# A change to a kernel

A Trainium2 kernel in raw Bass. Each change is traced through the code before it is run; then its result is given, and at the end why.

## The inputs

From the reference program:

~~~python
kernel_name = 'mk_vit_tower_d1_tok_img768_r4_592249'
~~~

The reference program's inputs, by name, type and shape:

~~~text
x: float32 [8, 3, 64, 64]
L0_tok_W0: float32 [64, 48]
L0_tok_b0: float32 [64]
L0_tok_W1: float32 [64, 192]
L0_tok_b1: float32 [64]
L0_tok_W2: float32 [64, 768]
L0_tok_b2: float32 [64]
L0_tok_Wf: float32 [192, 192]
L0_tok_bf: float32 [192]
L0_tok_idx0: int32 [4096]
L0_tok_idx1: int32 [1024]
L0_tok_idx2: int32 [256]
L0_attn_W_qkv: float32 [192, 576]
L0_attn_W_out: float32 [192, 192]
L0_attn_b_out: float32 [192]
L0_ffn_norm_scale: float32 [192]
L0_ffn_gate_w: float32 [16, 192]
L0_ffn_gate_b: float32 [16]
L0_ffn_mlp1_w: float32 [16, 768, 192]
L0_ffn_mlp1_b: float32 [16, 768]
L0_ffn_mlp2_w: float32 [16, 192, 384]
L0_ffn_mlp2_b: float32 [16, 192]
~~~

## The kernel

This version passes the check below. Parts that the changes do not touch are left out, as marked.

~~~python
import numpy as np
import concourse.bass as bass
from concourse import mybir
from contextlib import ExitStack
F32 = mybir.dt.float32
F16 = mybir.dt.float16
I32 = mybir.dt.int32
U32 = mybir.dt.uint32
ALU = mybir.AluOpType
ACT = mybir.ActivationFunctionType
AX = mybir.AxisListType
P = 128
NB, NTOK, D = 8, 256, 192
NT = NB * NTOK // P
ROWS = NB * NTOK
D1 = D - P
EMB, GP, CH = 64, 16, 3
HD = 16
NH, NH0 = D // HD, P // HD
HW = HD + 1
ND0 = NH0 * HW
NDW = NH * HW
QW = 2 * P
NE, TOPK, HID = 16, 4, 384
QT = ROWS // P
# ... lines 26 to 37 stand in the diff
SQ = 2.0 ** 9
LN_EPS, RMS_EPS, ATT_EPS = 1e-5, 1e-5, 1e-6
LIMIT, ALPHA = 7.0, 1.702
# ... lines 41 to 70 stand in the diff
        WA = sb("WA", [P, 2 * (QW + 2 * D) + 2 * D])
# ... lines 72 to 74 left out
        GW = sb("GW", [P, 2, NE])
# ... lines 76 to 82 stand in the diff
        mark = [0]
        def carve(shape, dt=F32, parts=P):
            n = 1
            for k in shape:
                n *= k
            words = n if dt != F16 else n // 2
            a = mark[0]
            mark[0] += words
            assert mark[0] <= RW, mark[0]
            v = R[0:parts, a:a + words]
            if dt != F32:
                v = v.bitcast(dt)
            if len(shape) == 1:
                return v
            names = "abcde"[:len(shape)]
            return v.rearrange("p (" + " ".join(names) + ") -> p " + " ".join(names),
                               **{names[k]: shape[k] for k in range(len(shape))})
# ... lines 100 to 134 left out
            return G1w, raw_c15, raw_d15
# ... lines 136 to 142 stand in the diff
        tail = mark[0]
        hnT = carve([2, 3, 256], F16)
        ek, rk, phk = carve([2, D]), carve([2, D]), carve([2, 2, D])
        vx = carve([2, 2, NDW])
# ... lines 147 to 179 stand in the diff
        bank = [pairs[(k + 1) // 2 % 4][:, (k + 1) % 2, :] for k in range(8)]
# ... lines 181 to 187 left out
        s_aw = sem("s_attention_weights_loaded")
        s_raw = [sem(f"s_expert_loaded{e}") for e in range(NE)]
        s_dup = sem("s_high_tails_doubled")
# ... lines 191 to 193 left out
        s_ms = sem("s_constants_set")
        s_h = sem("s_h_matmul"); s_he = sem("s_h_copied")
        s_dv = sem("s_vector_chain")
        s_hn = sem("s_hn"); s_hh = sem("s_hn_high"); s_hr = sem("s_hn_rows"); s_hnt = sem("s_hn_transposed"); s_hnte = sem("s_hnT_copied")
        s_kv = sem("s_kv"); s_q = sem("s_q"); s_ke = sem("s_k_parts"); s_qe = sem("s_q_parts")
        s_phk = sem("s_phi_k"); s_phq = sem("s_phi_q")
# ... lines 200 to 216 stand in the diff
        s_fin = sem("s_final")
        block = ctx.enter_context(nc.Block())
        def wait(eng, s, v):
# ... lines 220 to 225 stand in the diff
            sp.dma_start(C32[:, :], c32).then_inc(s_c, 16)
            sp.dma_start(C16[:, :], c16).then_inc(s_c, 16)
            sp.dma_start(srow_raw[:, :], sraw).then_inc(s_c, 16)
# ... lines 229 to 238 left out
            sp.dma_start(GB[:, :], gb).then_inc(s_aw, 16)
            sp.dma_start(WO[:, 0, :], wo[0:P, :]).then_inc(s_aw, 16)
            sp.dma_start(WO[0:D1 + 1, 1, :], wo[P:D + 1, :]).then_inc(s_aw, 16)
            load_expert(NE - 3)
            load_expert(NE - 2)
# ... lines 244 to 292 stand in the diff
            po.wait_ge(s_z, 1)
            po.memset(CT1[D1:D1 + 1, :], 1.0).then_inc(s_ms, 1)
            po.wait_ge(s_ms, 1)
            po.wait_ge(s_idx, 16)
            def take(dst, src, col, s):
                po.indirect_dma_start(out=dst, out_offset=None, in_=src,
                                      in_offset=bass.IndirectOffsetOnAxis(ap=idx_sb[:, col:col + 1], axis=0)).then_inc(s, 16)
# ... lines 300 to 303 left out
            for k in range(2):
# ... lines 305 to 360 stand in the diff
            po.wait_ge(s_fin, 16)
        chain = {}
        def link(eng, ins):
            chain["n"] = chain.get("n", 0) + 1
            ins.then_inc(s_dv, 1)
            eng.wait_ge(s_dv, chain["n"])
        @block.vector
        def _(ve):
# ... lines 369 to 430 left out
            ve.scalar_tensor_tensor(out=GS16[0:D1, 3, :], in0=GS[0:D1, 1, :], scalar=SQ, in1=GS16[0:D1, 2, :],
                                    op0=ALU.mult, op1=ALU.subtract).then_inc(s_al, 1)
# ... lines 433 to 435 left out
            copy_x0(1)
# ... lines 437 to 449 stand in the diff
                    ve.wait_ge(s_he, t // 2 + 1)
                    ins = ve.bn_stats(bst[:, t, :], h_all[:, t, :])
                link(ve, ins)
                for t in range(t0, t1):
# ... lines 454 to 460 stand in the diff
                for j in range(2):
# ... lines 462 to 500 left out
            def second_statistics(b):
# ... lines 502 to 507 left out
                ve.wait_ge(s_h2, b + 1)
# ... lines 509 to 514 stand in the diff
                wait(ve, s_th, b)
                for j in range(2):
                    ins = ve.tensor_scalar(tp[:, j, :], h_all[:, 2 * b + j, :], mv2[:, 2 * b + j, 0:1],
                                           rr[:, p, 1, j:j + 1], ALU.subtract, ALU.mult)
# ... lines 519 to 525 stand in the diff
                ve.wait_ge(s_ga, b + 1)
                ve.scalar_tensor_tensor(out=g_all[:, 2 * b:2 * b + 2, :],
                                        in0=bank[7][:, 384:416].rearrange("p (t e) -> p t e", t=2), scalar=1.0 / SQ,
                                        in1=GB[:, :].rearrange("p (t e) -> p t e", t=1).broadcast_to([P, 2, NE]),
                                        op0=ALU.mult, op1=ALU.add).then_inc(s_gc, 1)
            full = [P, 2, TOPK, NE]
            def choose(b):
# ... lines 533 to 543 left out
                link(ve, ve.tensor_tensor(oh[:, p], iota16.rearrange("p (a k e) -> p a k e", a=1, k=1).broadcast_to(full),
                                          ixf[:, :, :].rearrange("p t (k e) -> p t k e", e=1).broadcast_to(full), ALU.is_equal))
# ... lines 546 to 551 stand in the diff
                link(ve, ve.tensor_reduce(es[:, :], ew[:, p, :, :], AX.X, ALU.add))
                link(ve, ve.reciprocal(es[:, :], es[:, :]))
                link(ve, ve.scalar_tensor_tensor(out=ew[:, p, :, :], in0=ew[:, p, :, :], scalar=1.0 / (SA * S2),
                                                 in1=es[:, :].rearrange("p (t k) -> p t k", k=1).broadcast_to([P, 2, TOPK]),
# ... lines 556 to 602 stand in the diff
                if s + 2 < NB:
# ... lines 604 to 609 left out
                divide(s)
# ... lines 611 to 617 stand in the diff
                if s >= 2:
# ... lines 619 to 622 left out
                    choose(s - 2)
# ... lines 624 to 650 stand in the diff
            link(ve, ve.tensor_copy(cnt[:, 1, :], cnt_i))
            link(ve, ve.tensor_tensor_scan(cnt[:, 2, :], ones16[:, 0:NE], cnt[:, 1, :], 0.0, ALU.mult, ALU.add))
# ... lines 653 to 673 stand in the diff
# ... lines 674 to 697 left out
        def _(ac):
# ... lines 699 to 746 left out
            ac.activation(GS16[:, 2, :], GS[:, 1, :], ACT.Copy, scale=SQ).then_inc(s_ah, 1)
            high(13)
            high(14)
# ... lines 750 to 762 stand in the diff
                wait(ac, s_hnt, b - 1)
                ac.activation(hr[:, p, :, 0:D], hn, ACT.Copy).then_inc(s_hh, 1)
# ... lines 765 to 785 left out
            def copy_attT(b):
                ac.wait_ge(s_att_t, b + 1)
                wait(ac, s_o, b)
                ac.activation(attT[:, 0, :], bank[6][:, 0:256], ACT.Copy)
                ac.activation(attT[0:D1, 1, :], bank[6][0:D1, 256:512], ACT.Copy).then_inc(s_att, 1)
# ... lines 791 to 799 stand in the diff
                wait(ac, s_ga, b - 1)
                ac.activation(tpT[:, p, :, :].rearrange("p c n -> p (c n)"), tptb, ACT.Copy).then_inc(s_tpte, 1)
            def base(b):
# ... lines 803 to 806 left out
                ins.then_inc(s_base, 1)
# ... lines 808 to 824 stand in the diff
# ... lines 825 to 830 left out
# ... lines 831 to 852 stand in the diff
                ac.wait_ge(s_tr, t + 1)
                ac.activation(Ct[:, p, :, :], trs[p][:, 0:384].rearrange("p (c t) -> p c t", c=3), ACT.Copy)
                ac.activation(Cb[0:D1, p, :], trs[p][0:D1, 128:256], ACT.Copy).then_inc(s_tc, 1)
            def sigmoid(t):
                p = t % 2
                ac.wait_ge(s_l1, t + 1)
                ac.activation(sg[:, p, :], bank[1 + 2 * p][:, 0:HID], ACT.Sigmoid, scale=ALPHA / S1).then_inc(s_sg, 1)
            def high_half(t):
                p = t % 2
# ... lines 862 to 868 stand in the diff
                ac.activation(yv[:, t % 4, :], bank[5][:, 0:D], ACT.Copy,
                              scale=Gr32[:, t % RING, bass.ds(e + D, 1)]).then_inc(s_y, 1)
# ... lines 871 to 880 left out
        def _(pe):
# ... lines 882 to 915 left out
            for k in range(2):
                pe.wait_ge(s_by, 3 + k)
                for q in range(2):
# ... lines 919 to 925 left out
# ... lines 926 to 932 stand in the diff
                for j in range(2):
                    t = slice(P * (2 * b + j), P * (2 * b + j + 1))
                    o = bank[4 + b % 4][:, D * j:D * (j + 1)]
# ... lines 936 to 945 stand in the diff
                wait(pe, s_hnte, b)
# ... lines 947 to 951 left out
            def tp_transposes(b):
                p = b % 2
                pe.wait_ge(s_row, b + 1)
                wait(pe, s_gc, b)
# ... lines 956 to 962 stand in the diff
                pe.wait_ge(s_hnte, b + 1)
                wait(pe, s_ke, b)
# ... lines 965 to 985 left out
            def state(b):
# ... lines 987 to 993 stand in the diff
                    mm(a, phk[:, p, j, 0:P], vx[:, p, j, 0:ND0], start=False, stop=j == 1)
# ... lines 995 to 1039 left out
            def keep_busy(n):
                for _ in range(n):
                    mm(bank[1], ident16, W2s[:, 0, 0, 0:512], start=True, stop=True)
            def ranks(b):
# ... lines 1044 to 1051 left out
                mm(o[:, NE:2 * NE], ones16, Mx[:, 2 * b, :], start=False, stop=True).then_inc(s_rp, 1)
            def counts():
                pe.wait_ge(s_mr, NB)
                pe.wait_ge(s_ma, 2 * NB - 1)
                pe.wait_ge(s_ru, NB - 1)
# ... lines 1057 to 1073 stand in the diff
# ... lines 1074 to 1077 left out
                    tp_transposes(s - 2)
# ... lines 1079 to 1086 stand in the diff
                if s >= 2:
# ... lines 1088 to 1091 left out
            project(NB - 1)
# ... lines 1093 to 1120 stand in the diff
                pe.wait_ge(s_gr[t % RING], 16 * (t // RING + 1))
                wait(pe, s_tc, t - 1)
                for c in range(3):
# ... lines 1124 to 1130 stand in the diff
                e = experts[t]
                pe.wait_ge(s_tc, t + 1)
                wait(pe, s_u, t - 1)
# ... lines 1134 to 1172 left out
def kernel(x, L0_tok_W0, L0_tok_b0, L0_tok_W1, L0_tok_b1, L0_tok_W2, L0_tok_b2, L0_tok_Wf, L0_tok_bf,
# ... lines 1174 to 1185 left out
# ... lines 1186 to 1192 stand in the diff
# ... lines 1193 to 1208 left out
    sraw = _np.stack([ns[0:P], _np.concatenate([tail, one[0, D1:]]),
# ... lines 1210 to 1232 stand in the diff
    m1c = _np.concatenate([m1[:, P:D], b1[:, None], b1[:, None], pat, b2r, b2r], axis=1)
# ... lines 1234 to 1242 left out
    p1 = _np.tile(interpolation(64), (2, 1))
    m16 = interpolation(16)
# ... lines 1245 to 1254 stand in the diff
           for k, v in arrays.items()}
# ... lines 1256 to 1259 left out
~~~

## The check

Each version is built for the chip and then run in the instruction-level simulator with its race detector on. The run must end, and the outputs must be finite and agree with the reference within bounds. A version can fail by a data race, a semaphore race, a deadlock, NaN or inf, wrong values, a read of memory that it has not written, or a refusal by the build. The simulator fills memory that was never written with NaN and refuses most reads of bytes that still belong to an earlier tile.

## Change 1, to the kernel above

~~~diff
--- before.py
+++ after.py
@@ -26,12 +26,11 @@
 TILES = ROWS * TOPK // P + NE - 1
 STEPS = TILES
 RING = 8
-AHEAD = 6
-TAB = STEPS + 1
 ROWC = D1 + 5
-CAP = 2048
+CAP = ROWS + P
 HC = HID // P
-ROWT = D + D + 2 * NE
+ROWW = D + NE + 2
+BUFS = 4
 S1 = 2.0 ** 9
 S2 = 2.0 ** 9
 SA = 2.0 ** 9
@@ -41,30 +40,29 @@
 SIGMAX = float(1.0 / (1.0 + np.exp(-np.float64(LIMIT * ALPHA))))
 MAGIC = 1597463007.0
 def build(nc, x0, x1, x2, idx, w0t, w1t, w2t, wft, bcol, wqk, wo, gw, gb, m1a, m1c, m2, sraw,
-          c32, c16, p1, p2, out):
+          c32, c16, p1, p2, pads, out):
     with ExitStack() as ctx:
         def sb(name, shape, dt=F32):
             return ctx.enter_context(nc.sbuf_tensor(name, shape, dt))
         def sem(name):
             return ctx.enter_context(nc.semaphore(name))
-        t_dram = nc.dram_tensor("t_dram", [ROWS + P, ROWT // 2], F32, kind="Internal").ap()
+        xs = nc.dram_tensor("xs", [NE * CAP + P, ROWW], F32, kind="Internal").ap()
         acc_odd = nc.dram_tensor("acc_odd", [ROWS + P, D], F32, kind="Internal").ap()
         W1s = sb("W1s", [P, NE, 4, 2 * HID], F16)
         W2s = sb("W2s", [P, NE, 2, HC * D], F16)
-        C32 = sb("C32", [P, 128 + ND0 + 16 + 2 + NT + NE + 1])
-        C16 = sb("C16", [P, 128 * 3 + 256 + ND0 + 2 * NE + P], F16)
+        C32 = sb("C32", [P, 128 + ND0 + 16 + 2 + NE])
+        C16 = sb("C16", [P, 128 * 3 + ND0 + 2 * NE + P], F16)
         srow_raw = sb("srow_raw", [P, 4])
         srow = sb("srow", [P, 3])
         ident, bmask = C32[:, 0:128], C32[:, 128:128 + ND0]
         c0 = 128 + ND0
-        iota16, pcol, pcol_pad, idv = (C32[:, c0:c0 + NE], C32[:, c0 + 16:c0 + 17], C32[:, c0 + 17:c0 + 18],
-                                       C32[:, c0 + 18:c0 + 18 + NT])
-        emask, jcol = C32[:, c0 + 18 + NT:c0 + 18 + NT + NE], C32[:, c0 + 18 + NT + NE:c0 + 19 + NT + NE]
-        ident16, ustrict, ones16, iota256 = C16[:, 0:128], C16[:, 128:256], C16[:, 256:384], C16[:, 384:640]
-        den16 = C16[:, 640:640 + ND0]
-        base16 = C16[:, 640 + ND0:640 + ND0 + 2 * NE]
-        bcol16 = C16[0:ROWC, 640 + ND0 + 2 * NE:640 + ND0 + 2 * NE + P]
-        idx_sb = sb("idx_sb", [P, 42], I32)
+        iota16, pcol, offcol, capb = (C32[:, c0:c0 + NE], C32[:, c0 + 16:c0 + 17], C32[:, c0 + 17:c0 + 18],
+                                      C32[:, c0 + 18:c0 + 18 + NE])
+        ident16, ustrict, ones16 = C16[:, 0:128], C16[:, 128:256], C16[:, 256:384]
+        den16 = C16[:, 384:384 + ND0]
+        base16 = C16[:, 384 + ND0:384 + ND0 + 2 * NE]
+        bcol16 = C16[0:ROWC, 384 + ND0 + 2 * NE:384 + ND0 + 2 * NE + P]
+        idx_sb = sb("idx_sb", [P, 42 + NT], I32)
         WF0 = sb("WF0", [P, D])
         WF1 = sb("WF1", [D1 + 1, D])
         BC = sb("BC", [P, 2])
@@ -76,7 +74,7 @@
         GS = sb("GS", [P, 2, NE])
         GS16 = sb("GS16", [P, 4, NE], F16)
         GB = sb("GB", [P, NE])
-        lz = sb("lz", [P, 208])
+        lz = sb("lz", [P, D])
         h_all = sb("h_all", [P, NT, D])
         RW = 11136
         R = sb("R", [P, RW])
@@ -136,7 +134,7 @@
         mark[0] = 0
         bst, mv, mv2 = carve([NT, 6]), carve([NT, 2]), carve([NT, 2])
         rs1, ve1 = carve([NT]), carve([NT])
-        nw = carve([3, NT])
+        nw = carve([NT])
         vv, rr = carve([2, 2, 2]), carve([2, 2, 2])
         nw2 = carve([2, 3, 4])
         hn, hr = carve([2, D]), carve([2, 2, 2 * D], F16)
@@ -147,33 +145,29 @@
         eq, rq, phq = carve([2 * 256]), carve([2 * 256]), carve([2, 256])
         kvm = carve([NDW])
         assert mark[0] <= RW - 2 * ROWS
-        rows32 = carve([2, 2, D])
-        rows = rows32.rearrange("p s t n -> p (s t n)").bitcast(F16).rearrange("p (s t n) -> p s t n", s=2, t=2)
+        rowb = carve([BUFS, 2, ROWW])
+        rows = rowb.rearrange("p s t n -> p (s t n)").bitcast(F16).rearrange("p (s t n) -> p s t n", s=BUFS, t=2)
         att, zz = carve([2, D]), carve([2, 2 * NH])
         attT = carve([2, 256])
         tp = carve([2, D])
-        tpT = carve([2, 3, 256], F16)
         g_all = carve([NT, NE])
-        Boh = WA[:, 0:1024].bitcast(F16).rearrange("p (n c) -> p n c", n=8)
+        tpT = WA[:, 0:768].bitcast(F16).rearrange("p (s c n) -> p s c n", s=2, c=3)
         oh = WA[:, 1024:1280].rearrange("p (s t k e) -> p s t k e", s=2, t=2, k=TOPK)
-        Aoh = carve([8, P], F16)
         mx8, ix8 = carve([2, 8]), carve([2, 8], U32)
         ixf, ew, es = carve([2, TOPK]), carve([2, 2, TOPK]), carve([2])
-        ohw, combs = carve([2, TOPK, NE]), carve([2, 2, NE])
+        ohw = carve([2, TOPK, NE])
         Mx, Mall = carve([NT, NE], F16), carve([NB, NE], F16)
-        sl_i, sl, slf = carve([3, 8], I32), carve([2, 8], F16), carve([8])
-        Lsum = carve([2 * P])
+        sl_i = carve([BUFS, 8], I32)
         mark[0] = tail
-        cnt_i, cnt, tt_e = carve([NE], I32), carve([5, NE]), carve([4])
-        Sel, lpad, LiT = carve([2, TAB], F16), carve([TAB]), carve([2 * P], F16)
+        cnt_i, cnt, tt_e = carve([NE], I32), carve([6, NE]), carve([6])
         mark[0] = 4 * D
         Ct, Cb = carve([2, 3, P], F16), carve([2, P], F16, parts=67)
         sg, lin, uu, av = (carve([2, HID]) for _ in range(4))
         ah, al = carve([2, HID], F16), carve([2, HID], F16)
         yv = carve([4, D])
-        Li = sb("Li", [P, TAB], I32)
-        tab = sb("tab", [1, P], I32)
-        Grw = carve([RING * ROWT // 2])
+        tab = sb("tab", [1, 2, P], I32)
+        prow = sb("prow", [1, NE], I32)
+        Grw = carve([RING * ROWW])
         Gr = Grw.bitcast(F16).rearrange("p (s n) -> p s n", s=RING)
         Gr32 = Grw.rearrange("p (s n) -> p s n", s=RING)
         pairs = [ctx.enter_context(nc.psum_tensor(f"pair{k}", [P, 2, 512], F32)) for k in range(4)]
@@ -200,17 +194,17 @@
         s_stt = sem("s_state"); s_kvm = sem("s_state_masked"); s_nd = sem("s_num_den"); s_atr = sem("s_att_rows"); s_att_t = sem("s_att_transposed")
         s_att = sem("s_attT_copied"); s_o = sem("s_attention_out"); s_h2 = sem("s_h2")
         s_tp = sem("s_tp"); s_th = sem("s_high_rows"); s_tpt = sem("s_tp_transposed"); s_tpte = sem("s_tpT_copied")
-        s_ga = sem("s_gate"); s_row = sem("s_rows_ready"); s_rowd = [sem(f"s_rows_stored{k}") for k in range(2)]
+        s_ga = sem("s_gate"); s_row = sem("s_rows_ready")
         s_z = sem("s_zero_rows"); s_zd = sem("s_zeros_stored")
-        s_mv = sem("s_second_statistics"); s_rr = sem("s_second_roots"); s_po = sem("s_gpsimd_chain")
+        s_mv = sem("s_second_statistics"); s_rr = sem("s_second_roots")
         s_gs = sem("s_gate_weights_scaled"); s_gc = sem("s_gates_copied"); s_ah = sem("s_attention_weights_high"); s_al = sem("s_attention_weights_low")
-        s_nx = sem("s_top_negated"); s_ex = sem("s_top_exp"); s_cb = sem("s_comb_ready"); s_cbd = [sem(f"s_comb_stored{k}") for k in range(2)]
+        s_nx = sem("s_top_negated"); s_ex = sem("s_top_exp"); s_cb = sem("s_comb_ready")
         s_mr = sem("s_members"); s_ma = sem("s_members_summed"); s_rp = sem("s_rank"); s_ru = sem("s_rank_used"); s_sl = sem("s_slots")
-        s_oha = sem("s_onehot_tile"); s_ohs = sem("s_onehot_scaled"); s_ohb = sem("s_onehot_row"); s_ohu = sem("s_onehot_used")
-        s_sel = sem("s_selection"); s_la = sem("s_list_added"); s_li = sem("s_list_selected")
+        s_idr = sem("s_row_numbers"); s_sct = [sem(f"s_rows_scattered{k}") for k in range(BUFS)]
+        s_cn = sem("s_counts"); s_pr = sem("s_pad_starts"); s_pad = sem("s_pads_stored")
         s_base = sem("s_base"); s_based = sem("s_base_stored")
         s_tabt = sem("s_table_columns"); s_tabp = sem("s_table_row"); s_tab = sem("s_table_ready")
-        s_gr = [sem(f"s_tile_gathered{k}") for k in range(RING)]
+        s_gr = [sem(f"s_tile_loaded{k}") for k in range(RING)]
         s_tr = sem("s_tile_transposed"); s_tc = sem("s_tile_copied"); s_l1 = sem("s_hidden"); s_sg = sem("s_sigmoid")
         s_lin = sem("s_linear_clipped"); s_u = sem("s_gated"); s_a = sem("s_a"); s_at = sem("s_a_transposed"); s_ahi = sem("s_a_high"); s_alo = sem("s_a_low")
         s_l2 = sem("s_y"); s_y = sem("s_y_weighted"); s_sc = [sem(f"s_scattered{k}") for k in range(2)]
@@ -220,6 +214,11 @@
             if v > 0:
                 eng.wait_ge(s, v)
         NCONST = 3 * 16
+        def store_pads(eng, experts):
+            eng.wait_ge(s_pr, 1)
+            for e in experts:
+                a = eng.value_load(prow[0:1, e:e + 1], min_val=0, max_val=NE * CAP - P)
+                eng.dma_start(xs[bass.ds(a, P), :], pads).then_inc(s_pad, 16)
         @block.sync
         def _(sp):
             sp.dma_start(idx_sb[:, :], idx).then_inc(s_idx, 16)
@@ -244,49 +243,27 @@
             sp.wait_ge(s_by, 2)
             sp.wait_ge(s_x, 6)
             load_expert(NE - 1)
+            sp.wait_ge(s_lo, NE)
+            sp.dma_start(W1s[D1:P, :, 2, :], W1s[0:D1, :, 2, :]).then_inc(s_dup, 16)
             sp.wait_ge(s_z, 1)
             for t in range(NT + 1):
-                sp.dma_start(acc_odd[t * P:(t + 1) * P, :], lz[:, 0:D]).then_inc(s_zd, 16)
-            sp.dma_start(out[ROWS:ROWS + P, :], lz[:, 0:D]).then_inc(s_zd, 16)
-            sp.dma_start(t_dram[ROWS:ROWS + P, :], lz[:, 0:ROWT // 2]).then_inc(s_zd, 16)
-            sp.wait_ge(s_lo, NE)
-            sp.dma_start(W1s[D1:P, :, 2, :], W1s[0:D1, :, 2, :]).then_inc(s_dup, 16)
-            tv = t_dram[0:ROWS, :].rearrange("(t p) n -> p t n", p=P)
+                sp.dma_start(acc_odd[t * P:(t + 1) * P, :], lz[:, :]).then_inc(s_zd, 16)
+            sp.dma_start(out[ROWS:ROWS + P, :], lz[:, :]).then_inc(s_zd, 16)
+            sp.dma_start(xs[NE * CAP:NE * CAP + P, :], pads).then_inc(s_pad, 16)
             ov = out[0:ROWS, :].rearrange("(t p) n -> p t n", p=P)
-            for b in range(NB + 1):
-                if b < NB:
-                    sp.wait_ge(s_row, b + 1)
-                    sp.dma_start(tv[:, 2 * b:2 * b + 2, 0:D], rows32[:, b % 2, :, :]).then_inc(s_rowd[b % 2], 16)
-                    sp.wait_ge(s_base, b + 1)
-                    sp.dma_start(ov[:, 2 * b:2 * b + 2, :], h_all[:, 2 * b:2 * b + 2, :]).then_inc(s_based, 16)
-                if b >= 1:
-                    c = b - 1
-                    sp.wait_ge(s_cb, c + 1)
-                    sp.dma_start(tv[:, 2 * c:2 * c + 2, D:D + NE], combs[:, c % 2, :, :]).then_inc(s_cbd[c % 2], 16)
-        def roots(eng, b, then):
-            p = b % 2
-            var, mean = mv2[:, 2 * b:2 * b + 2, 1], mv2[:, 2 * b:2 * b + 2, 0]
-            f = "p a t -> p (a t)"
-            y, v = rr[:, p, :, :].rearrange(f), vv[:, p, :, :].rearrange(f)
-            s0, s1, s2 = nw2[:, p, 0, :], nw2[:, p, 1, :], nw2[:, p, 2, :]
-            then(eng.tensor_scalar(vv[:, p, 0, :], var, LN_EPS, None, ALU.add))
-            then(eng.tensor_scalar(s0[:, 0:2], vv[:, p, 0, :], RMS_EPS, None, ALU.mult))
-            then(eng.tensor_tensor(vv[:, p, 1, :], s0[:, 0:2], var, ALU.add))
-            then(eng.tensor_scalar(y.bitcast(I32), v.bitcast(I32), -0.5, MAGIC, ALU.mult, ALU.add))
-            for _ in range(3):
-                then(eng.tensor_tensor(s0, y, y, ALU.mult))
-                then(eng.tensor_tensor(s1, s0, v, ALU.mult))
-                then(eng.tensor_scalar(s2, s1, -0.5, 1.5, ALU.mult, ALU.add))
-                then(eng.tensor_tensor(y, y, s2, ALU.mult))
-            then(eng.tensor_tensor(s0[:, 0:2], mean, rr[:, p, 0, :], ALU.mult))
-            eng.tensor_scalar(s1[:, 0:2], s0[:, 0:2], -1.0, None, ALU.mult)
-            eng.tensor_scalar(s2[:, 0:2], rr[:, p, 0, :], 1.0, None, ALU.add).then_inc(s_rr, 1)
-        def onehot_row(eng, b):
-            eng.wait_ge(s_sl, b + 1)
-            wait(eng, s_ohu, b)
-            for n in range(8):
-                ins = eng.tensor_scalar(Boh[:, n, :], iota256, slf[:, n:n + 1], None, ALU.is_equal)
-            ins.then_inc(s_ohb, 1)
+            for b in range(NB):
+                sp.wait_ge(s_base, b + 1)
+                sp.dma_start(ov[:, 2 * b:2 * b + 2, :], h_all[:, 2 * b:2 * b + 2, :]).then_inc(s_based, 16)
+            store_pads(sp, range(0, NE // 2))
+            sp.wait_ge(s_tab, 1)
+            sp.wait_ge(s_pad, 16 * (NE + 1))
+            for k in range(BUFS):
+                sp.wait_ge(s_sct[k], 16 * 8 * NB // BUFS)
+            for t in range(STEPS):
+                off = sp.value_load(tab[0:1, 1, t:t + 1], min_val=0, max_val=NE * CAP)
+                if t >= RING:
+                    sp.wait_ge(s_sc[t % 2], 16 * ((t - RING) // 2 + 1))
+                sp.dma_start(Gr32[:, t % RING, :], xs[bass.ds(off, P), :]).then_inc(s_gr[t % RING], 16)
         @block.gpsimd
         def _(po):
             po.memset(lz[:, :], 0.0).then_inc(s_z, 1)
@@ -305,56 +282,37 @@
                 for j in range(16):
                     q = 16 * k + j
                     take(G0w[:, 24 * q:24 * (q + 1)], x0, q, s_g0[k])
-            po.wait_ge(s_he, NB)
+            po.wait_ge(s_h, 1)
+            po.wait_ge(s_lo, NE)
             po.memset(vx[:, :, :, :], 1.0).then_inc(s_ms, 1)
             po.wait_ge(s_ms, 2)
+            po.wait_ge(s_h, NB)
             po.memset(attT[D1:D1 + 1, 1, :], 1.0).then_inc(s_ms, 1)
             po.wait_ge(s_ms, 3)
             po.memset(Mall[:, 0, :], 0.0).then_inc(s_ma, 1)
-            def members(b):
-                po.wait_ge(s_mr, b + 1)
-                po.wait_ge(s_ma, 2 * b + 1)
-                po.tensor_tensor(Mall[:, b + 1, :], Mall[:, b, :], Mx[:, 2 * b, :], ALU.add).then_inc(s_ma, 1)
-                po.wait_ge(s_ma, 2 * b + 2)
-                po.tensor_tensor(Mall[:, b + 1, :], Mall[:, b + 1, :], Mx[:, 2 * b + 1, :], ALU.add).then_inc(s_ma, 1)
-            links = [0]
-            def then(ins):
-                links[0] += 1
-                ins.then_inc(s_po, 1)
-                po.wait_ge(s_po, links[0])
-            for s in range(1, NB + 1):
-                b = s - 1
-                po.wait_ge(s_mv, b + 1)
-                wait(po, s_row, b - 1)
-                wait(po, s_base, b - 1)
-                roots(po, b, then)
-                if s >= 3:
-                    members(s - 3)
-                    onehot_row(po, s - 3)
-            members(NB - 2)
-            onehot_row(po, NB - 2)
+            for b in range(NB):
+                q = b % BUFS
+                po.wait_ge(s_sl, b + 1)
+                po.tensor_copy(rowb[:, q, :, D + NE:D + NE + 1].bitcast(I32),
+                               idx_sb[:, 42 + 2 * b:42 + 2 * b + 2].rearrange("p (t n) -> p t n", n=1)).then_inc(s_idr, 1)
+                po.wait_ge(s_idr, b + 1)
+                for j in range(2):
+                    for k in range(TOPK):
+                        n = TOPK * j + k
+                        po.indirect_dma_start(out=xs, out_offset=bass.IndirectOffsetOnAxis(ap=sl_i[:, q, n:n + 1], axis=0),
+                                              in_=rowb[:, q, j, :], in_offset=None).then_inc(s_sct[q], 16)
             po.wait_ge(s_tab, 1)
-            po.wait_ge(s_rowd[0], 16 * NB // 2)
-            po.wait_ge(s_rowd[1], 16 * NB // 2)
-            po.wait_ge(s_cbd[0], 16 * NB // 2)
-            po.wait_ge(s_cbd[1], 16 * NB // 2)
-            po.wait_ge(s_zd, 16 * (NT + 3))
-            def gather(t):
-                po.indirect_dma_start(out=Gr32[:, t % RING, :], out_offset=None, in_=t_dram,
-                                      in_offset=bass.IndirectOffsetOnAxis(ap=Li[:, t:t + 1], axis=0)).then_inc(s_gr[t % RING], 16)
-            for t in range(AHEAD):
-                gather(t)
-                if t == 0:
-                    po.memset(Cb[D1:67, :, :], 1.0).then_inc(s_ms, 1)
+            for k in range(BUFS):
+                po.wait_ge(s_sct[k], 16 * 8 * NB // BUFS)
+            po.memset(Cb[D1:67, :, :], 1.0).then_inc(s_ms, 1)
+            po.wait_ge(s_zd, 16 * (NT + 2))
             po.wait_ge(s_based, 16 * NB)
             for t in range(STEPS):
                 po.wait_ge(s_y, t + 1)
                 wait(po, s_sc[t % 2], 16 * (t // 2))
-                po.indirect_dma_start(out=(out, acc_odd)[t % 2],
-                                      out_offset=bass.IndirectOffsetOnAxis(ap=Li[:, t:t + 1], axis=0),
+                li = Gr32[:, t % RING, D + NE:D + NE + 1].bitcast(I32)
+                po.indirect_dma_start(out=(out, acc_odd)[t % 2], out_offset=bass.IndirectOffsetOnAxis(ap=li, axis=0),
                                       in_=yv[:, t % 4, :], in_offset=None, compute_op=ALU.add).then_inc(s_sc[t % 2], 16)
-                if t + AHEAD < STEPS:
-                    gather(t + AHEAD)
             for k in range(2):
                 po.wait_ge(s_sc[k], 16 * ((STEPS + 1 - k) // 2))
             po.dma_start(out[0:ROWS, :], acc_odd[0:ROWS, :], accum_op=ALU.add, max_dma_last_dim=4096).then_inc(s_fin, 16)
@@ -437,13 +395,12 @@
             copy_level0(1)
             low(15)
             ve.wait_ge(s_lo, NE)
-            def rsqrt(y, v, s0, s1, s2):
+            def rsqrt(y, v, s0):
                 link(ve, ve.tensor_scalar(y.bitcast(I32), v.bitcast(I32), -0.5, MAGIC, ALU.mult, ALU.add))
                 for _ in range(3):
-                    link(ve, ve.tensor_tensor(s0, y, y, ALU.mult))
-                    link(ve, ve.tensor_tensor(s1, s0, v, ALU.mult))
-                    link(ve, ve.tensor_scalar(s2, s1, -0.5, 1.5, ALU.mult, ALU.add))
-                    link(ve, ve.tensor_tensor(y, y, s2, ALU.mult))
+                    link(ve, ve.scalar_tensor_tensor(out=s0, in0=y, scalar=-0.5, in1=v, op0=ALU.mult, op1=ALU.mult))
+                    link(ve, ve.tensor_tensor(s0, s0, y, ALU.mult))
+                    link(ve, ve.scalar_tensor_tensor(out=y, in0=s0, scalar=1.5, in1=y, op0=ALU.add, op1=ALU.mult))
             def first_statistics(b0, b1):
                 t0, t1 = 2 * b0, 2 * b1
                 for t in range(t0, t1):
@@ -454,7 +411,7 @@
                     ins = ve.bn_aggr(mv[:, t, :], bst[:, t, :])
                 link(ve, ins)
                 link(ve, ve.tensor_scalar(ve1[:, t0:t1], mv[:, t0:t1, 1], LN_EPS, None, ALU.add))
-                rsqrt(rs1[:, t0:t1], ve1[:, t0:t1], nw[:, 0, t0:t1], nw[:, 1, t0:t1], nw[:, 2, t0:t1])
+                rsqrt(rs1[:, t0:t1], ve1[:, t0:t1], nw[:, t0:t1])
             def normalise(b):
                 p = b % 2
                 wait(ve, s_hr, b)
@@ -509,6 +466,21 @@
                 for j in range(2):
                     ins = ve.bn_aggr(mv2[:, 2 * b + j, :], bst[:, 2 * b + j, :])
                 ins.then_inc(s_mv, 1)
+            def roots(b):
+                p = b % 2
+                var, mean = mv2[:, 2 * b:2 * b + 2, 1], mv2[:, 2 * b:2 * b + 2, 0]
+                f = "p a t -> p (a t)"
+                y, v = rr[:, p, :, :].rearrange(f), vv[:, p, :, :].rearrange(f)
+                s0, s1, s2 = nw2[:, p, 0, :], nw2[:, p, 1, :], nw2[:, p, 2, :]
+                ve.wait_ge(s_mv, b + 1)
+                wait(ve, s_base, b - 1)
+                link(ve, ve.tensor_scalar(vv[:, p, 0, :], var, LN_EPS, None, ALU.add))
+                link(ve, ve.scalar_tensor_tensor(out=vv[:, p, 1, :], in0=vv[:, p, 0, :], scalar=RMS_EPS, in1=var,
+                                                 op0=ALU.mult, op1=ALU.add))
+                rsqrt(y, v, s0)
+                ve.scalar_tensor_tensor(out=s1[:, 0:2], in0=mean, scalar=-1.0, in1=rr[:, p, 0, :],
+                                        op0=ALU.mult, op1=ALU.mult)
+                ve.tensor_scalar(s2[:, 0:2], rr[:, p, 0, :], 1.0, None, ALU.add).then_inc(s_rr, 1)
             def second_norm(b):
                 p = b % 2
                 ve.wait_ge(s_rr, b + 1)
@@ -519,7 +491,7 @@
                 ins.then_inc(s_tp, 1)
             def low_rows(b):
                 ve.wait_ge(s_th, b + 1)
-                r2 = rows[:, b % 2, :, :]
+                r2 = rows[:, b % BUFS, :, :]
                 ve.tensor_tensor(r2[:, :, D:D + D1], tp[:, :, P:D], r2[:, :, P:D], ALU.subtract)
                 ve.tensor_tensor(r2[:, :, D + D1:2 * D], tp[:, :, 0:P], r2[:, :, 0:P], ALU.subtract).then_inc(s_row, 1)
             def gates(b):
@@ -546,6 +518,12 @@
                 with nc.allow_low_precision(reason="sums of zeros and one one are exact"):
                     ve.tensor_reduce(Mx[:, 2 * b:2 * b + 2, :], oh[:, p].rearrange("p t k e -> p t e k"), AX.X,
                                      ALU.add).then_inc(s_mr, 1)
+                if b < NB - 1:
+                    ve.wait_ge(s_mr, b + 1)
+                    ve.wait_ge(s_ma, 2 * b + 1)
+                    ve.tensor_tensor(Mall[:, b + 1, :], Mall[:, b, :], Mx[:, 2 * b, :], ALU.add).then_inc(s_ma, 1)
+                    ve.wait_ge(s_ma, 2 * b + 2)
+                    ve.tensor_tensor(Mall[:, b + 1, :], Mall[:, b + 1, :], Mx[:, 2 * b + 1, :], ALU.add).then_inc(s_ma, 1)
             def weights(b):
                 p = b % 2
                 ve.wait_ge(s_ex, b + 1)
@@ -556,47 +534,25 @@
                                                  op0=ALU.mult, op1=ALU.mult))
                 link(ve, ve.tensor_tensor(ohw[:, :, :, :], oh[:, p],
                                           ew[:, p, :, :].rearrange("p t (k e) -> p t k e", e=1).broadcast_to(full), ALU.mult))
-                wait(ve, s_cbd[p], 16 * (b // 2))
-                ve.tensor_reduce(combs[:, p, :, :], ohw[:, :, :, :].rearrange("p t k e -> p t e k"), AX.X,
+                ve.tensor_reduce(rowb[:, b % BUFS, :, D:D + NE], ohw[:, :, :, :].rearrange("p t k e -> p t e k"), AX.X,
                                  ALU.add).then_inc(s_cb, 1)
                 ve.wait_ge(s_cb, b + 1)
-            def add_list(b):
-                ve.wait_ge(s_ohu, b + 1)
-                part = bank[4][:, 256:512]
-                if b == 0:
-                    ve.tensor_copy(Lsum, part).then_inc(s_la, 1)
-                elif b < NB - 1:
-                    ve.wait_ge(s_la, b)
-                    ve.tensor_tensor(Lsum, Lsum, part, ALU.add).then_inc(s_la, 1)
-                else:
-                    ve.wait_ge(s_la, b)
-                    ve.tensor_tensor(LiT, Lsum, part, ALU.add).then_inc(s_la, 1)
             def slots(b):
                 p = b % 2
                 ve.wait_ge(s_rp, b + 1)
                 ranks = bank[5][:, 416:416 + 2 * NE].rearrange("p (t k e) -> p t k e", t=2, k=1).broadcast_to(full)
                 ve.tensor_tensor(ohw[:, :, :, :], oh[:, p], ranks, ALU.mult).then_inc(s_ru, 1)
                 ve.wait_ge(s_ru, b + 1)
-                with nc.allow_low_precision(reason="whole numbers below 32768"):
-                    link(ve, ve.tensor_reduce(sl_i[:, 0, :].rearrange("p (t k) -> p t k", t=2), ohw[:, :, :, :], AX.X, ALU.add))
-                ve.tensor_single_scalar(sl_i[:, 1, :], sl_i[:, 0, :], 8, ALU.logical_shift_right)
-                link(ve, ve.tensor_single_scalar(sl_i[:, 2, :], sl_i[:, 0, :], 255, ALU.bitwise_and))
-                wait(ve, s_ohb, b)
-                ve.tensor_copy(slf, sl_i[:, 2, :])
-                ve.tensor_copy(sl[:, :, :], sl_i[:, 1:3, :]).then_inc(s_sl, 1)
-            def onehot_tile(b):
+                with nc.allow_low_precision(reason="whole numbers below 65536"):
+                    ve.tensor_reduce(sl_i[:, b % BUFS, :].rearrange("p (t k) -> p t k", t=2), ohw[:, :, :, :], AX.X,
+                                     ALU.add).then_inc(s_sl, 1)
                 ve.wait_ge(s_sl, b + 1)
-                if b >= 1:
-                    add_list(b - 1)
-                ve.tensor_tensor(Aoh[:, :, :], iota256[:, 0:P].rearrange("p (n c) -> p n c", n=1).broadcast_to([P, 8, P]),
-                                 sl[:, 0, :].rearrange("p (n c) -> p n c", c=1).broadcast_to([P, 8, P]),
-                                 ALU.is_equal).then_inc(s_oha, 1)
             first_statistics(0, 2)
             normalise(0)
             low_normal(0)
             normalise(1)
             low_normal(1)
-            first_statistics(2, NB)
+            first_statistics(2, 4)
             phi_k(0)
             phi_q(0)
             for s in range(NB):
@@ -611,7 +567,10 @@
                 if s >= 3:
                     weights(s - 3)
                     slots(s - 3)
-                    onehot_tile(s - 3)
+                if s >= 1:
+                    roots(s - 1)
+                if s == 0:
+                    first_statistics(4, NB)
                 if s + 1 < NB:
                     phi_k(s + 1)
                     phi_q(s + 1)
@@ -624,27 +583,22 @@
                 if s >= 1:
                     low_rows(s - 1)
             second_statistics(NB - 1)
+            roots(NB - 1)
             choose(NB - 3)
+            second_norm(NB - 1)
             weights(NB - 3)
             slots(NB - 3)
-            onehot_tile(NB - 3)
-            second_norm(NB - 1)
+            low_rows(NB - 1)
             gates(NB - 2)
-            low_rows(NB - 1)
             choose(NB - 2)
             weights(NB - 2)
             slots(NB - 2)
             gates(NB - 1)
             choose(NB - 1)
-            onehot_tile(NB - 2)
+            ve.wait_ge(s_cn, 1)
+            ve.tensor_tensor(prow[:, :], bank[5][0:1, 448:448 + NE], capb[0:1, :], ALU.add).then_inc(s_pr, 1)
             weights(NB - 1)
             slots(NB - 1)
-            onehot_tile(NB - 1)
-            wait(ve, s_ohu, NB - 1)
-            ve.tensor_tensor(Boh[:, :, :], iota256.rearrange("p (n c) -> p n c", n=1).broadcast_to([P, 8, 256]),
-                             sl[:, 1, :].rearrange("p (n c) -> p n c", c=1).broadcast_to([P, 8, 256]),
-                             ALU.is_equal).then_inc(s_ohb, 1)
-            ve.wait_ge(s_rp, NB)
             link(ve, ve.tensor_scalar(cnt[:, 0, :], bank[5][:, 448:448 + NE], 127.0, None, ALU.add))
             link(ve, ve.tensor_copy(cnt_i, cnt[:, 0, :]))
             link(ve, ve.tensor_single_scalar(cnt_i, cnt_i, 7, ALU.logical_shift_right))
@@ -653,21 +607,17 @@
             ve.tensor_scalar(cnt[:, 4, :], cnt[:, 2, :], pcol, None, ALU.is_le)
             link(ve, ve.tensor_tensor(cnt[:, 3, :], cnt[:, 2, :], cnt[:, 1, :], ALU.subtract))
             ve.tensor_reduce(tt_e[:, 0:1], cnt[:, 4, :], AX.X, ALU.add)
-            link(ve, ve.tensor_tensor(cnt[:, 0, :], cnt[:, 3, :], emask, ALU.mult))
-            ve.tensor_scalar(tt_e[:, 1:2], tt_e[:, 0:1], float(NE - 1), None, ALU.min).then_inc(s_tabt, 1)
-            link(ve, ve.tensor_reduce(tt_e[:, 2:3], cnt[:, 0, :], AX.X, ALU.add))
-            link(ve, ve.tensor_tensor(tt_e[:, 2:3], tt_e[:, 2:3], jcol, ALU.add))
-            link(ve, ve.tensor_scalar(tt_e[:, 3:4], tt_e[:, 2:3], 1.0, None, ALU.add))
-            for k in range(2):
-                ins = ve.tensor_scalar(Sel[:, k, :], iota256[:, 0:TAB], tt_e[:, 2 + k:3 + k], None, ALU.is_equal)
-            ins.then_inc(s_sel, 1)
+            link(ve, ve.scalar_tensor_tensor(out=cnt[:, 5, :], in0=cnt[:, 3, :], scalar=float(-P), in1=capb,
+                                             op0=ALU.mult, op1=ALU.add))
+            ve.tensor_scalar(cnt[:, 0, :], iota16, tt_e[:, 0:1], None, ALU.is_equal)
+            ve.tensor_scalar(tt_e[:, 1:2], tt_e[:, 0:1], float(NE - 1), None, ALU.min)
+            link(ve, ve.tensor_scalar(tt_e[:, 4:5], tt_e[:, 0:1], float(NE), None, ALU.is_lt))
+            link(ve, ve.tensor_tensor(cnt[:, 0, :], cnt[:, 0, :], cnt[:, 5, :], ALU.mult))
+            link(ve, ve.tensor_reduce(tt_e[:, 3:4], cnt[:, 0, :], AX.X, ALU.add))
+            link(ve, ve.tensor_scalar(tt_e[:, 3:4], tt_e[:, 3:4], offcol, None, ALU.add))
+            ve.tensor_scalar(tt_e[:, 2:3], tt_e[:, 3:4], tt_e[:, 4:5], float(NE * CAP), ALU.mult, ALU.add).then_inc(s_tabt, 1)
             ve.wait_ge(s_tabp, 1)
-            ve.tensor_copy(tab[:, :], bank[2][0:1, 0:P])
-            add_list(NB - 1)
-            ve.wait_ge(s_li, 1)
-            link(ve, ve.tensor_scalar(lpad, bank[3][:, 0:TAB], 0.0, pcol_pad, ALU.is_equal, ALU.mult))
-            ve.scalar_tensor_tensor(out=Li[:, :], in0=bank[3][:, 0:TAB], scalar=-1.0, in1=lpad,
-                                    op0=ALU.add, op1=ALU.add).then_inc(s_tab, 1)
+            ve.tensor_copy(tab.rearrange("p a t -> p (a t)"), bank[2][0:1, 0:2 * P]).then_inc(s_tab, 1)
             def gated(t):
                 p = t % 2
                 ve.wait_ge(s_l1, t + 1)
@@ -750,13 +700,12 @@
             high(15)
             copy_x0(1)
             copy_level0(1)
-            for b in range(NB):
+            def copy_h(b):
                 ac.wait_ge(s_h, b + 1)
                 if b == 2:
                     ac.wait_ge(s_lo, NE - 1)
                 ac.activation(h_all[:, 2 * b:2 * b + 2, :], bank[4 + b % 4][:, 0:2 * D].rearrange("p (t n) -> p t n", t=2),
                               ACT.Copy).then_inc(s_he, 1)
-            ac.wait_ge(s_ms, 3)
             def high_normal(b):
                 p = b % 2
                 ac.wait_ge(s_hn, b + 1)
@@ -791,9 +740,8 @@
             def high_rows(b):
                 p = b % 2
                 ac.wait_ge(s_tp, b + 1)
-                wait(ac, s_rowd[p], 16 * (b // 2))
-                wait(ac, s_tpt, b - 1)
-                ac.activation(rows[:, p, :, 0:D], tp, ACT.Copy).then_inc(s_th, 1)
+                wait(ac, s_sct[b % BUFS], 16 * 8 * (b // BUFS))
+                ac.activation(rows[:, b % BUFS, :, 0:D], tp, ACT.Copy).then_inc(s_th, 1)
             def copy_tpT(b):
                 p = b % 2
                 ac.wait_ge(s_tpt, b + 1)
@@ -808,17 +756,17 @@
             def exp_top(b):
                 ac.wait_ge(s_nx, b + 1)
                 ac.activation(ew[:, b % 2, :, :], ew[:, b % 2, :, :], ACT.Exp).then_inc(s_ex, 1)
-            def scale_onehot(b):
-                ac.wait_ge(s_oha, b + 1)
-                for j in range(2):
-                    a = Aoh[:, TOPK * j:TOPK * (j + 1), :]
-                    ins = ac.activation(a, a, ACT.Copy, scale=idv[:, 2 * b + j:2 * b + j + 1])
-                ins.then_inc(s_ohs, 1)
+            for b in range(6):
+                copy_h(b)
             high_normal(0)
+            copy_h(6)
             high_normal(1)
+            copy_h(7)
             copy_hnT(0)
+            ac.wait_ge(s_ms, 2)
             kv_parts(0)
             q_parts(0)
+            ac.wait_ge(s_ms, 3)
             for s in range(NB):
                 if s + 2 < NB:
                     high_normal(s + 2)
@@ -831,22 +779,18 @@
                 if s + 1 < NB:
                     kv_parts(s + 1)
                     q_parts(s + 1)
-                if s >= 3:
-                    scale_onehot(s - 3)
                 copy_attT(s)
                 if s >= 1:
                     high_rows(s - 1)
                     base(s - 1)
             copy_tpT(NB - 2)
             exp_top(NB - 3)
-            scale_onehot(NB - 3)
             high_rows(NB - 1)
             base(NB - 1)
             copy_tpT(NB - 1)
             exp_top(NB - 2)
             exp_top(NB - 1)
-            scale_onehot(NB - 2)
-            scale_onehot(NB - 1)
+            store_pads(ac, range(NE // 2, NE))
             ac.wait_ge(s_ms, 4)
             def copy_tile(t):
                 p = t % 2
@@ -862,7 +806,7 @@
                 ac.wait_ge(s_at, t + 1)
                 ac.activation(ah[:, p, :], bank[6][:, 0:HID], ACT.Copy, scale=SA / (S1 * S1)).then_inc(s_ahi, 1)
             def weighted(t):
-                e = ac.value_load(tab[0:1, t:t + 1], min_val=0, max_val=NE - 1)
+                e = ac.value_load(tab[0:1, 0, t:t + 1], min_val=0, max_val=NE - 1)
                 ac.wait_ge(s_l2, t + 1)
                 if t >= 4:
                     ac.wait_ge(s_sc[t % 2], 16 * ((t - 4) // 2 + 1))
@@ -926,7 +870,7 @@
                     mm(l0bank[q][0:EMB, :], W0T, X0T[:, q, :], start=True, stop=True).then_inc(s_x, 1)
             pe.wait_ge(s_xe, 10)
             pe.wait_ge(s_xa, 8)
-            for b in range(NB):
+            def embed(b):
                 wait(pe, s_he, b - 3)
                 if b == 3:
                     pe.wait_ge(s_xa, 12)
@@ -936,10 +880,6 @@
                     mm(o, CT0[:, t], WF0[:, :], start=True, stop=False)
                     ins = mm(o, CT1[:, t], WF1[:, :], start=False, stop=True)
                 ins.then_inc(s_h, 1)
-            pe.wait_ge(s_aw, 16 * 5)
-            pe.wait_ge(s_al, 1)
-            pe.wait_ge(s_he, NB)
-            pe.wait_ge(s_ms, 3)
             def hn_transposes(b):
                 p = b % 2
                 pe.wait_ge(s_hr, b + 1)
@@ -956,7 +896,7 @@
                 for j in range(2):
                     for c in range(3):
                         ins = pe.transpose(tptb[:, 256 * c + P * j:256 * c + P * (j + 1)],
-                                           rows[:, p, j, P * c:P * (c + 1)], ident16)
+                                           rows[:, b % BUFS, j, P * c:P * (c + 1)], ident16)
                 ins.then_inc(s_tpt, 1)
             def kv(b):
                 p = b % 2
@@ -987,7 +927,6 @@
                 p = b % 2
                 pe.wait_ge(s_phk, b + 1)
                 wait(pe, s_kvm, b)
-                wait(pe, s_la, b - 4)
                 a, c = bank[4][:, 0:ND0], bank[4][0:D1, ND0:NDW]
                 mm(a, ones16[0:1, :], den16[0:1, :], start=True, stop=False)
                 for j in range(2):
@@ -1057,17 +996,17 @@
                 o = bank[5][:, 448:448 + NE]
                 mm(o, ones16, Mall[:, NB - 1, :], start=True, stop=False)
                 mm(o, ones16, Mx[:, NT - 2, :], start=False, stop=False)
-                mm(o, ones16, Mx[:, NT - 1, :], start=False, stop=True)
-            def onehots(b):
-                pe.wait_ge(s_ohs, b + 1)
-                pe.wait_ge(s_ohb, b + 1)
-                wait(pe, s_la, b)
-                for n in range(8):
-                    ins = mm(bank[4][:, 256:512], Aoh[:, n, :], Boh[:, n, :], start=n == 0, stop=n == 7)
-                ins.then_inc(s_ohu, 1)
+                mm(o, ones16, Mx[:, NT - 1, :], start=False, stop=True).then_inc(s_cn, 1)
+            for b in range(6):
+                embed(b)
             hn_transposes(0)
+            embed(6)
+            embed(7)
+            pe.wait_ge(s_aw, 16 * 5)
+            pe.wait_ge(s_al, 1)
             kv(0)
             query(0)
+            pe.wait_ge(s_he, NB)
             for s in range(NB):
                 state(s)
                 if s >= 1:
@@ -1079,8 +1018,6 @@
                 if s >= 3:
                     ranks(s - 3)
                 num_den(s)
-                if s >= 4:
-                    onehots(s - 4)
                 if s + 1 < NB:
                     kv(s + 1)
                     query(s + 1)
@@ -1093,28 +1030,20 @@
             tp_transposes(NB - 2)
             ranks(NB - 3)
             gate(NB - 2)
-            onehots(NB - 4)
-            keep_busy(12)
+            keep_busy(16)
             tp_transposes(NB - 1)
             keep_busy(4)
             ranks(NB - 2)
             gate(NB - 1)
-            onehots(NB - 3)
-            keep_busy(8)
+            keep_busy(12)
             counts()
             ranks(NB - 1)
-            onehots(NB - 2)
             keep_busy(8)
-            onehots(NB - 1)
-            keep_busy(6)
             pe.wait_ge(s_tabt, 1)
-            mm(bank[2][0:1, 0:P], tt_e[:, 1:2], ident, start=True, stop=True).then_inc(s_tabp, 1)
-            pe.wait_ge(s_la, NB)
-            pe.wait_ge(s_sel, 1)
             for k in range(2):
-                ins = mm(bank[3][:, 0:TAB], LiT[:, P * k:P * (k + 1)], Sel[:, k, :], start=k == 0, stop=k == 1)
-            ins.then_inc(s_li, 1)
-            keep_busy(16)
+                ins = mm(bank[2][0:1, P * k:P * (k + 1)], tt_e[:, 1 + k:2 + k], ident, start=True, stop=True)
+            ins.then_inc(s_tabp, 1)
+            keep_busy(40)
             pe.wait_ge(s_dup, 16)
             pe.wait_ge(s_tab, 1)
             def tile_transposes(t):
@@ -1124,7 +1053,7 @@
                     ins = pe.transpose(trs[t % 2][:, P * c:P * (c + 1)], Gr[:, t % RING, P * c:P * (c + 1)], ident16)
                 ins.then_inc(s_tr, 1)
             def expert(t):
-                return bass.ds(pe.value_load(tab[0:1, t:t + 1], min_val=0, max_val=NE - 1), 1)
+                return bass.ds(pe.value_load(tab[0:1, 0, t:t + 1], min_val=0, max_val=NE - 1), 1)
             experts = {}
             def hidden(t):
                 p = t % 2
@@ -1186,7 +1115,8 @@
     i0 = A(L0_tok_idx0).reshape(2, 128, 16).transpose(1, 0, 2).reshape(128, 32)
     i1 = A(L0_tok_idx1).reshape(64, 2, 8).transpose(1, 0, 2).reshape(128, 8)
     i2 = A(L0_tok_idx2).reshape(16, 8, 2).transpose(1, 0, 2).reshape(128, 2)
-    idx = _np.concatenate([i0, i1, i2], axis=1)
+    ids = _np.arange(ROWS, dtype=i0.dtype).reshape(NT, P).T
+    idx = _np.concatenate([i0, i1, i2, ids], axis=1)
     wft = _np.concatenate([A(L0_tok_Wf).T, A(L0_tok_bf)[None]], axis=0)
     b0, b1_, b2_ = A(L0_tok_b0), A(L0_tok_b1), A(L0_tok_b2)
     bcol = _np.stack([_np.concatenate([b0, b1_]), _np.concatenate([b2_, b2_])], axis=1)
@@ -1210,23 +1140,20 @@
                       _np.concatenate([tail, one[1, D1:]]), _np.concatenate([tail, tail])], axis=1)
     r = _np.arange(P)
     c0 = 128 + ND0
-    c32 = _np.zeros((P, c0 + 19 + NT + NE), f32)
+    c32 = _np.zeros((P, c0 + 18 + NE), f32)
     c32[:, 0:128] = _np.eye(P)
     c32[:, 128:c0] = (r[:, None] // HD) == (_np.arange(ND0)[None, :] // HW)
     c32[:, c0:c0 + NE] = _np.arange(NE)
     c32[:, c0 + 16] = r
-    c32[:, c0 + 17] = ROWS + 1 + r
-    c32[:, c0 + 18:c0 + 18 + NT] = r[:, None] + P * _np.arange(NT) + 1
-    c32[:, c0 + 18 + NT:c0 + 18 + NT + NE] = (r[:, None] // 8) == _np.arange(NE)[None, :]
-    c32[:, c0 + 18 + NT + NE] = 2 * (r % 8)
-    c16 = _np.zeros((P, 640 + ND0 + 2 * NE + P), _np.float16)
+    c32[:, c0 + 17] = P * r - NE * CAP
+    c32[:, c0 + 18:c0 + 18 + NE] = CAP * _np.arange(NE)
+    c16 = _np.zeros((P, 384 + ND0 + 2 * NE + P), _np.float16)
     c16[:, 0:128] = _np.eye(P)
     c16[:, 128:256] = r[:, None] < r[None, :]
     c16[:, 256:384] = 1
-    c16[:, 384:640] = _np.arange(256)
-    c16[:, 640:640 + ND0] = _np.arange(ND0) % HW == HD
-    c16[:, 640 + ND0:640 + ND0 + 2 * NE] = CAP * (_np.arange(2 * NE) % NE)
-    c16[D1 + 3:ROWC, 640 + ND0 + 2 * NE:] = SA
+    c16[:, 384:384 + ND0] = _np.arange(ND0) % HW == HD
+    c16[:, 384 + ND0:384 + ND0 + 2 * NE] = CAP * (_np.arange(2 * NE) % NE)
+    c16[D1 + 3:ROWC, 384 + ND0 + 2 * NE:] = SA
     pat = _np.zeros((NE, 1, 2 * HID), f32)
     pat[:, 0, HID:] = 1
     b2r = _np.concatenate([A(L0_ffn_mlp2_b), _np.zeros((NE, 2 * HID - D), f32)], axis=1)[:, None]
@@ -1245,10 +1172,12 @@
     p2 = _np.zeros((P, 512), f32)
     for q in range(8):
         p2[16 * q:16 * q + 16, 256 * (q % 2):256 * (q % 2) + 256] = m16
+    pads = _np.zeros((P, ROWW), f32)
+    pads[:, D + NE] = (ROWS + r).astype(_np.int32).view(f32)
     arrays = {"x0": x0, "x1": x1, "x2": x2, "idx": idx, "w0t": A(L0_tok_W0).T, "w1t": A(L0_tok_W1).T,
               "w2t": A(L0_tok_W2).T, "wft": wft, "bcol": bcol, "wqk": wqk, "wo": wo,
               "gw": gw, "gb": gb, "m1a": m1[:, 0:P], "m1c": m1c, "m2": m2,
-              "sraw": sraw, "c32": c32, "c16": c16, "p1": p1, "p2": p2}
+              "sraw": sraw, "c32": c32, "c16": c16, "p1": p1, "p2": p2, "pads": pads}
     arrays = {k: _np.ascontiguousarray(v) for k, v in arrays.items()}
     nc = _bacc.Bacc("TRN2", target_bir_lowering=False, num_devices=1)
     aps = {k: nc.dram_tensor(f"in_{k}", v.shape, _mybir.dt.from_np(v.dtype), kind="ExternalInput").ap()
~~~

### Trace

1. Hunks in order.
 - Constants: CAP 2176, ROWW 210, BUFS 4. The list table gives way to DRAM `xs`, per-expert regions of CAP rows.
 - C32/C16 are re-laid and idx_sb gains 16 columns. `nw` shrinks and rowb replaces rows32. tpT moves into WA, and Aoh, Boh, combs and Lsum go. tab is [1,2,P], prow is new, Grw is 8*210.
 - Semaphores: s_idr, s_sct, s_cn, s_pr and s_pad are new. s_rowd, s_cbd, s_oh*, s_la and s_li go.
 - SP: zero rows, pad stores, tile loads. Pool: row numbers, 8 scatters per block. Vector: roots, Mall sums, prow, offsets.
 - ACT: copy_h interleaved, high_rows waits on s_sct, half of the pads. PE: embed split around hn_transposes(0), s_cn on counts, no onehots, two-row table.
 - Host: ids, constants, pads.

2. Is R large enough? bst, mv, mv2 160; rs1, ve1 192; nw 208; vv, rr 224; nw2 248; hn 632; hr 1400 = tail. hnT 2168, ek/rk/phk 3704, vx 4520, eq/rq/phq 6056, kvm 6260, below 7040. rowb adds 1680: 7940. att 8324, zz 8372, attT 8884, tp 9268, g_all 9524, then to sl_i about 9934, below 11136. Tile phase: yv ends at 5888, Grw at 7568. It fits.

3. rowb runs from 6260 to 7940, and by `assert mark[0] <= RW - 2 * ROWS` the last 4096 words look like CT0/CT1. Can rows overwrite tokens still being read? ACT writes rows only after copy_h(7), which waits `s_h` 8, the last embed. Mall and attT memsets follow `po.wait_ge(s_h, NB)`. Both are ordered.

4. Slot reuse in rowb. `wait(ac, s_sct[b % BUFS], 16 * 8 * (b // BUFS))`: b=0 waits 0; b=4 waits 128, exactly eight scatters of block 0; b=7 waits 128 on slot 3. Vector's low rows follow s_th, and weights(b) and Pool's ids follow those, so combs, ids and sl_i inherit this wait. The totals 16*8*8/4 = 256 per semaphore match both final waits.

5. Could that new wait hang ACT? At s, high_rows(s-1) needs slots(s-5), issued by Vector at step s-2. high_rows(7) needs slots(3), issued at s=6. The tail also advances: tp_transposes(6) → exp_top(5) → slots(5) → low_rows(7) → gates(6) → tp_transposes(7) → slots(6) → gates(7) → choose(7). No cycle in the printed waits.

6. Addresses. Region e starts at 2176e; 2176*15 = 32640 = 255*128, exact in fp16. Count at most 2048, so pads end at 2176e+2176, inside the region. prow at most 34688 = NE*CAP-P, its bound. Tile offset: CAP e - 128 start_e + 128 t - NE*CAP, times valid, plus NE*CAP; an idle tile gives 34816, where SP stored pads, and `xs` has NE*CAP+P rows. A last tile reaches at most 127 rows past its count, all padded. s_pad: 8+8+1 DMAs = 16*17, the awaited value. s_zd: 17+1 = 18 = NT+2.

7. Gr ring: for t=8 SP waits s_sc[0] ≥ 16, scatter 0; for t=9 s_sc[1] ≥ 16; for t=78 parity 0 ≥ 16*36, scatter 70. The scatter of t-8 follows s_y, hence the transposes and the weighting, so the slot is free. Grw overlaps rowb, but loads begin after all s_sct.

8. roots on Vector: s0 = -0.5*y*v, times y, then (s0+1.5)*y is Newton's step. s1 = -mean*r and s2 = r+1 as before. Links separate dependents, and s_rr follows the last write.

9. Column D+NE+1 of rowb is scattered, yet no printed line writes it under that name. R was staging memory earlier; its carves at lines 100 to 134 are left out. Nothing computes with that column afterwards. It stays a small risk of an unwritten read.

10. tpT in WA words 0:768. Boh held words 0:1024 before, written while kv for later blocks was still to run, so those words were dead after the weight split; PE waits s_al before kv(0), and copy_tpT(0) follows PE work. Ordered.

11. hn_transposes(0) now runs before embed(6) and embed(7). Its output bank is in left-out lines. kv(0) waits s_hnte, which ACT signals after copy_h(7), so kv's banks are safe. Undecided for the transposes only.

12. Readers of the counts. PE issues
`mm(o, ones16, Mx[:, NT - 1, :], ...).then_inc(s_cn, 1)` into bank[5] columns 448:464, and next `ranks(NB - 1)`. Its last printed line is `mm(o[:, NE:2 * NE], ...)...then_inc(s_rp, 1)`, and slots reads its result from `bank[5][:, 416:416 + 2 * NE]`: the same bank. Vector does `ve.wait_ge(s_cn, 1)` and then reads `bank[5][0:1, 448:448 + NE]` into prow. Before, Vector's first count read came after `ve.wait_ge(s_rp, NB)`, when PE had left the bank; that wait is removed.

13. Does anything hold ranks(7) until the prow read ends? The completion signal is s_pr, waited on only in store_pads by SP and ACT. The left-out ranks lines are unchanged, so they cannot name s_pr. Vector's other signals after prow are s_cb 8, s_ru 8, s_sl 8 and later links, then s_tabt, s_tab and those of the tile phase; ranks(7) must precede slots(7), which gives s_ru 8 and s_sl 8. Its natural inputs (s_mr 8, s_ma 15, s_ru 7) were already met by counts. keep_busy(12) stands before counts, and none lies between counts and ranks(7).

14. Timing: Vector finishes choose(7), which gives s_mr 8, and blocks on s_cn, so it reads as soon as counts ends, while PE starts writing bank 5 on quadrant 0. The Trainium skill's PSUM page states that a TensorE write and a VectorE read in one bank and quadrant collide even at disjoint columns and calls for guarding by bank. Partition 0 lies in a quadrant that ranks writes.

15. Later count reads at 448 come after slots(7), which waited s_rp 8, so only the prow read is exposed. The table read of bank[2] runs beside keep_busy in bank[1], different banks.

16. Ranking: arithmetic, totals and slot reuse hold. The unordered access is Vector's prow read of bank 5 against PE's ranks(7), met in the tail before any tile is loaded. The unwritten pad column and the unseen transpose bank are weaker. The forecast is a PSUM bank conflict reported as a data race; doubt remains over how the detector treats disjoint columns and over the unseen ranks waits.

Verdict before the run: it fails with a data race (chance of passing: 33 in 100).

### Result

The version read memory that it had not written, or went out of bounds.

~~~text
RuntimeError: Attempt to read data for sbuf tensor R (id: 24) accessed memory that's partially uninitialized
~~~

## Trying a fix

Step 9 found it: each scatter reads all 210 words of `rowb[:, q, j, :]`, but only words 0 to 208 are written. Word D + NE + 1 = 209 lies in tensor `R` (id 24) and likely had no earlier staging write. Nothing uses it, so ROWW should drop it.

~~~diff
--- before.py
+++ after.py
@@ -30,5 +30,5 @@
 CAP = ROWS + P
 HC = HID // P
-ROWW = D + NE + 2
+ROWW = D + NE + 1
 BUFS = 4
 S1 = 2.0 ** 9
~~~

At 209 words, the high and low halves, the 16 weights and the row number fill every scattered word. `xs`, `pads`, `rowb` and `Grw` all take their width from ROWW, and the carves shrink, so space holds. The odd width keeps 4-byte alignment. The main risk is the bank 5 read into `prow` beside `ranks(NB - 1)`, which the first fault may have hidden; the columns are disjoint, so the detector may accept it. Chance of passing: 66 in 100.

The patched version failed with a data race.

~~~text
PsumBankConflict: PSUM bank conflict (core 0): DVE READ(pair3) and the earlier PE WRITE(pair3) both use PSUM bank 6, partitions 0-31, and nothing orders them: the earlier instruction is PE instruction #655 and engine DVE is only synchronized with PE instructions through #650. Two engines may not access one 2048-byte PSUM bank within the same 32-partition quadrant at the same time, reads included and whether or not their bytes overlap (here partitions 0-127 on PE and 0-0 on DVE): the bank is one single-ported RAM per partition and the hardware does not arbitrate. On trn2 the NEFF runs to completion and NRT reports TRAINIUM_NC_ERROR_TYPE_PSUM_COLLISION (NRT_EXEC_COMPLETED_WITH_ERR, code 1004), a colliding read can return corrupted data and a colliding Activation or DVE write is mostly dropped; measured for every pairing of a PE write, an Activation read or write and a DVE read or write in one block, clean across quadrants and across banks. Order the two with a semaphore wait, or put them on different banks. (neuron-cc's scheduler fences such pairs, in a pass concourse does not run; Til
~~~

### A second try, on top of the first

The unwritten read is gone, and the fault it hid shows, the one of steps 12 to 14. Both accesses lie in pair3: `bank[5]` is `pairs[3][:, 0, :]`, bank 6 in the message. The DVE read of partition 0 is the one into `prow`. It waits `s_cn` 1, synchronized with PE through #650, likely the end of `counts()`. The PE write #655 over partitions 0-127 is likely in `ranks(NB - 1)`, which follows at once. The change moved this first count read ahead of Vector's wait for `s_rp` NB. A repair can hold `ranks(NB - 1)` until the read ends, which `s_pr` signals. Waiting for `s_rp` before the read would also order them, but would put the pad starts behind the ranks; PE's wait keeps them early. The later count reads follow `s_rp` 8, and bank 5 is next written after `s_tab`.

~~~diff
--- before.py
+++ after.py
@@ -1038,4 +1038,5 @@
             keep_busy(12)
             counts()
+            pe.wait_ge(s_pr, 1)
             ranks(NB - 1)
             keep_busy(8)
~~~

The wait puts every matmul of `ranks(NB - 1)` after the `prow` read. It adds no cycle: Vector reaches that read after `choose(NB - 1)`, whose inputs PE supplied before `counts()`, and then needs only `s_cn`. `weights(NB - 1)` and `slots(NB - 1)` come later on Vector. The tile phase has not yet been seen to run; its load, pad and scatter counts agree, so a further hidden fault is the remaining doubt. Chance of passing: 84 in 100.

The patched version passed the check.

The passing run bears out both causes and the pair of edits; the patched version was not run on a chip. The added wait cures the bank 5 conflict: `ranks(NB - 1)` writes the bank that the `prow` read uses, and while both use it one of them has to follow the other. It gives up only the overlap of those two. That #650 and #655 belong to `counts()` and the ranks rested on left-out lines and was marked likely.

## Why change 1 failed

Two rules decide the case. The first comes from the check: a scatter's read of unwritten memory fails, whatever the use of the value. Before the change each row in `t_dram` was exactly as wide as its fields, `ROWT // 2` = 208 words, and rows and weights were stored by two DMAs, each naming only the columns it stored.

The second is the bank and quadrant rule of step 14. Disjoint columns do not excuse a pair of engines. Before the change Vector's first count read came after `slots(NB - 1)`, which waits for `s_rp` 8, and after its own `ve.wait_ge(s_rp, NB)`, so it was behind the last matmul of `ranks(NB - 1)`.

On a chip only a stale padding word would travel through `xs`, and no printed line uses it, so the first failure is the checker's objection only (not run on a chip). The bank conflict is a hazard of the hardware itself.

The trace in hindsight. Step 9 found the place and let it go: "Nothing computes with that column afterwards. It stays a small risk of an unwritten read." It leaned on earlier staging in R, and weighed the word's use where the check asks whether it was written.

Step 16 then ranked it below the bank 5 suspicion. The scatters begin with block 0, long before the tail, so the unwritten read had to rank first.

Steps 12 to 14 were right about the conflict between the `prow` read and `ranks(NB - 1)`: it showed once the first fault was gone. Step 16's doubt over disjoint columns is settled, since the detector goes by bank and quadrant. The space sums and semaphore totals of steps 2, 4, 6 and 7 recount correctly.

To carry over. When a change packs several fields into one row buffer and moves whole rows by DMA, add up the written column ranges against the row width. Under this check an unused padding word that nothing has written fails at the first transfer that reads it. When a change moves a PSUM read ahead of a wait, look for the next write by another engine to that bank in the same 32-partition quadrant, whatever its columns.
